# A change to a kernel

A Trainium2 kernel in Tile for eight cores. Each change is traced through the code before it is run; then its result is given, and at the end why.

## The inputs

From the reference program:

~~~python
kernel_name = 'mk_conv_seq_d2_conv_nchw512_0b164e'
~~~

The reference program's inputs, by name, type and shape, before any split over the cores:

~~~text
x: bfloat16 [8, 512, 32, 32]
L0_conv_gn_gamma: bfloat16 [512]
L0_conv_gn_beta: bfloat16 [512]
L0_conv_wq: bfloat16 [512, 512]
L0_conv_bq: bfloat16 [512]
L0_conv_wk: bfloat16 [512, 512]
L0_conv_bk: bfloat16 [512]
L0_conv_wv: bfloat16 [512, 512]
L0_conv_bv: bfloat16 [512]
L0_conv_wo: bfloat16 [512, 512]
L0_conv_bo: bfloat16 [512]
L0_conv_ln_gamma: bfloat16 [512]
L0_conv_ln_beta: bfloat16 [512]
L1_conv_gn_scale: bfloat16 [512]
L1_conv_gn_bias: bfloat16 [512]
L1_conv_qkv_w: bfloat16 [1536, 512]
L1_conv_qkv_b: bfloat16 [1536]
L1_conv_proj_w: bfloat16 [512, 512]
L1_conv_proj_b: bfloat16 [512]
~~~

## The kernel

This version passes the check below.

~~~python
from collections import deque
import concourse.bass as bass
from concourse import mybir
from concourse.kernels.custom_comms.operand import get_peer_info
from concourse.libnrt import PhysicalAddress, logical_to_physical_core_id
from concourse.masks import make_identity
BF = mybir.dt.bfloat16
F32 = mybir.dt.float32
ALU = mybir.AluOpType
AF = mybir.ActivationFunctionType
ENG = mybir.EngineType
P = 128
C = 512
T = 1024
NT = C // P
GROUPS = [list(range(8))]
def input_shard_spec():
    return {}
class Layer:
    pass
def kernel(tc, ins, outs):
    nc = tc.nc
    out = outs[0]
    with (
        tc.sbuf_pool(name="const", bufs=1) as const,
        tc.sbuf_pool(name="work", bufs=1) as work,
        tc.sbuf_pool(name="pp", bufs=6) as pp,
        tc.sbuf_pool(name="small", bufs=3) as small,
        tc.psum_pool(name="spool", bufs=3) as spool,
        tc.psum_pool(name="apool", bufs=1) as apool,
        tc.psum_pool(name="mpool", bufs=1) as mpool,
        tc.manual_schedule(engines={ENG.PE, ENG.Activation}),
    ):
        _emit(tc, nc, ins, out, const, work, pp, small, spool, apool, mpool)
def _emit(tc, nc, ins, out, const, work, pp, small, spool, apool, mpool):
    xb = work.tile([P, NT, T], BF, name="xb")
    pid = nc.sync.partition_id()
    xin = ins["x"].rearrange("b (ct p) h w -> b ct p (h w)", p=P)
    for ct in range(NT):
        nc.sync.dma_start(out=xb[:, ct, :], in_=xin[bass.ds(pid, 1), ct].rearrange("b p t -> (b p) t"))
    rows = [
        ("L0_conv_gn_gamma", 4), ("L0_conv_gn_beta", 4), ("L0_conv_bq", 4), ("L0_conv_bk", 4),
        ("L0_conv_bv", 4), ("L0_conv_ln_gamma", 4), ("L0_conv_ln_beta", 4),
        ("L1_conv_gn_scale", 4), ("L1_conv_gn_bias", 4), ("L1_conv_qkv_b", 12), ("L1_conv_proj_b", 4),
    ]
    ident = const.tile([P, P], BF, name="ident")
    make_identity(nc, ident[:])
    gmat = const.tile([P, 8, 16], F32, name="gmat")
    nc.gpsimd.memset(gmat[:], 1.0 / 16.0)
    nc.gpsimd.affine_select(out=gmat[:], in_=gmat[:], compare_op=ALU.is_ge, fill=0.0, base=0,
                            pattern=[[-16, 8], [0, 16]], channel_multiplier=1)
    nc.gpsimd.affine_select(out=gmat[:], in_=gmat[:], compare_op=ALU.is_ge, fill=0.0, base=15,
                            pattern=[[16, 8], [0, 16]], channel_multiplier=-1)
    nc.scalar.preload_act_table_set("natural_log_exp_and_others")
    nrow = sum(n for _, n in rows)
    vrows = [const.tile([16, P], BF, name="vrow0"), const.tile([nrow - 16, P], BF, name="vrow1")]
    col = {}
    r0 = 0
    for i, (name, n) in enumerate(rows):
        eng, part, off = (nc.scalar, vrows[0], 0) if i < 4 else (nc.gpsimd, vrows[1], 16)
        eng.dma_start(out=part[r0 - off:r0 - off + n, :], in_=ins[name].rearrange("(n p) -> n p", p=P))
        col[name] = r0
        r0 += n
    bo_row = const.tile([P, C], BF, name="bo_row")
    nc.vector.memset(bo_row[:], 0.0)
    nc.gpsimd.dma_start(out=bo_row[0:1, :], in_=ins["L0_conv_bo"].rearrange("(a n) -> a n", a=1))
    wsrc = [
        ("q0", ins["L0_conv_wq"][:, :]), ("k0", ins["L0_conv_wk"][:, :]),
        ("v0", ins["L0_conv_wv"][:, :]), ("o0", ins["L0_conv_wo"][:, :]),
        ("q1", ins["L1_conv_qkv_w"][0:C, :]), ("k1", ins["L1_conv_qkv_w"][C:2 * C, :]),
        ("v1", ins["L1_conv_qkv_w"][2 * C:3 * C, :]), ("o1", ins["L1_conv_proj_w"][:, :]),
    ]
    wn, wT = {}, {}
    for name, src in wsrc:
        wn[name] = work.tile([P, NT, C], BF, name="wn", bufs=4)
        nc.sync.dma_start(out=wn[name][:], in_=src.rearrange("(ot p) c -> p ot c", p=P))
        wT[name] = work.tile([P, NT, C], BF, name="wT_" + name)
    e0 = const.tile([P, P], BF, name="e0")
    nc.vector.memset(e0[:], 0.0)
    nc.vector.memset(e0[0:1, :], 1.0)
    cols = const.tile([P, nrow], F32, name="cols")
    def cvec(name, i):
        return cols[:, col[name] + i:col[name] + i + 1]
    def cvec4(name, off=0):
        return cols[:, col[name] + off:col[name] + off + 4]
    def ps_big(dt=F32):
        return spool.tile([P, 2, 512] if dt == F32 else [P, 4, 512], dt, name="S")
    def ps_misc(shape, dt=F32):
        return mpool.tile(shape, dt, name="m")
    def transpose_weight(name, evac):
        ps = ps_big(BF)
        for ct in range(NT):
            for ot in range(NT):
                nc.tensor.transpose(ps[:, ct, ot * P:(ot + 1) * P], wn[name][:, ot, ct * P:(ct + 1) * P], ident[:])
        evac(out=wT[name][:], in_=ps[:])
    def load_cols(part):
        c0, n = (0, 16) if part == 0 else (16, nrow - 16)
        psv = mpool.tile([P, n], BF, name="m")
        nc.tensor.transpose(psv[:], vrows[part][:], ident[0:n, 0:n])
        nc.vector.tensor_copy(out=cols[:, c0:c0 + n], in_=psv[:])
    def rsqrt(dst, src):
        lnv = small.tile([P, dst.shape[1]], F32, name="lnv", bufs=4)
        nc.scalar.activation(out=lnv[:], in_=src, func=AF.Ln)
        nc.scalar.activation(out=dst, in_=lnv[:], func=AF.Exp, scale=-0.5)
    def mean_e2(me, stats, ct, nchunk):
        mv = small.tile([P, 2], F32, name="mv", bufs=4)
        nc.vector.bn_aggr(out=mv[:], in_=stats[:, ct, 0:nchunk, :])
        nc.vector.tensor_copy(out=me[:, 0, ct:ct + 1], in_=mv[:, 0:1])
        nc.vector.scalar_tensor_tensor(out=me[:, 1, ct:ct + 1], in0=mv[:, 0:1], scalar=mv[:, 0:1], in1=mv[:, 1:2],
                                       op0=ALU.mult, op1=ALU.add)
    def group_norm(src, dst, me, gamma, beta):
        pg = mpool.tile([P, 2, NT], F32, name="m")
        nc.tensor.matmul(pg[:], gmat[:].rearrange("p a b -> p (a b)"), me[:], start=True, stop=True)
        gm = small.tile([P, 2, NT], F32, name="gm")
        nc.vector.tensor_copy(out=gm[:], in_=pg[:])
        m2 = small.tile([P, NT], F32, name="m2")
        nc.vector.tensor_tensor(out=m2[:], in0=gm[:, 0, :], in1=gm[:, 0, :], op=ALU.mult)
        ve = small.tile([P, NT], F32, name="ve")
        nc.vector.scalar_tensor_tensor(out=ve[:], in0=gm[:, 1, :], scalar=1e-5, in1=m2[:], op0=ALU.add, op1=ALU.subtract)
        rs = small.tile([P, NT], F32, name="rs")
        rsqrt(rs[:], ve[:])
        a = small.tile([P, NT], F32, name="ga")
        nc.vector.tensor_tensor(out=a[:], in0=rs[:], in1=gamma, op=ALU.mult)
        t = small.tile([P, NT], F32, name="gt")
        nc.vector.tensor_tensor(out=t[:], in0=gm[:, 0, :], in1=a[:], op=ALU.mult)
        b = small.tile([P, NT], F32, name="gb")
        nc.vector.tensor_tensor(out=b[:], in0=beta, in1=t[:], op=ALU.subtract)
        for ct in range(NT):
            nc.vector.tensor_scalar(out=dst[:, ct, :], in0=src[:, ct, :], scalar1=a[:, ct:ct + 1], scalar2=b[:, ct:ct + 1],
                                    op0=ALU.mult, op1=ALU.add)
    qt = work.tile([P, NT, T], BF, name="qt")
    kt = work.tile([P, NT, T], BF, name="kt")
    vx = work.tile([P, 8, 8, 65], BF, name="vx")
    nc.vector.memset(vx[:, :, :, 64:65], 1.0)
    ctxT = work.tile([P, NT, T], BF, name="ctxT")
    def run_layer(xn, w, biasq, biask, biasv, scale, on_range, tail, before_v):
        done = set()
        queue = deque()
        def gen_qk(dst, wt, bias, p, h):
            ps = ps_misc([P, 512])
            for ct in range(NT):
                nc.tensor.matmul(ps[:], wt[:, ct, p * P:(p + 1) * P], xn[:, ct, h * 512:(h + 1) * 512],
                                 start=ct == 0, stop=ct == NT - 1)
                if ct == NT - 1:
                    nc.vector.tensor_scalar(out=dst[:, p, h * 512:(h + 1) * 512], in0=ps[:], scalar1=bias(p), scalar2=None, op0=ALU.add)
                yield 1.0
        def lead_qk(dst, wt, bias, p, evac):
            ps = ps_big()
            for h in range(2):
                for ct in range(NT):
                    nc.tensor.matmul(ps[:, h, :], wt[:, ct, p * P:(p + 1) * P], xn[:, ct, h * 512:(h + 1) * 512],
                                     start=ct == 0, stop=ct == NT - 1)
            o = dst[:, p, :].rearrange("p (a b) -> p a b", a=2)
            if evac == 0:
                nc.vector.tensor_scalar(out=o, in0=ps[:], scalar1=bias(p), scalar2=None, op0=ALU.add)
            else:
                nc.scalar.activation(out=o, in_=ps[:], func=AF.Identity, bias=bias(p))
        def lead_v(k2, evac):
            ps = ps_big()
            for e in range(2):
                k = 2 * k2 + e
                for ct in range(NT):
                    nc.tensor.matmul(ps[:, e, :], xn[:, ct, k * P:(k + 1) * P], wT["v" + w][:, ct, :], start=ct == 0, stop=ct == NT - 1)
            o = vx[:, 2 * k2:2 * k2 + 2, :, 0:64]
            i = ps[:].rearrange("p e (h d) -> p e h d", d=64)
            if evac == 0:
                nc.vector.tensor_copy(out=o, in_=i)
            else:
                nc.scalar.copy(out=o, in_=i)
        def gen_ctxT(parts):
            ps = ps_misc([P, 2, 256], BF)
            for n, (ctx, p, q) in enumerate(parts):
                for j in range(2):
                    nc.tensor.transpose(ps[:, n, j * P:(j + 1) * P], ctx[:, 2 * j:2 * j + 2, :].rearrange("p a b -> p (a b)"), ident[:])
                    if n == len(parts) - 1 and j == 1:
                        for m, (_, pm, qm) in enumerate(parts):
                            nc.vector.tensor_scalar(out=ctxT[:, pm, qm * 256:(qm + 1) * 256], in0=ps[:, m, :], scalar1=biasv(pm),
                                                    scalar2=None, op0=ALU.add)
                    yield 0.25
        def push(key, gen):
            queue.append((key, gen))
        def step():
            key, gen = queue[0]
            try:
                return next(gen)
            except StopIteration:
                queue.popleft()
                done.add(key)
                return 0.0
        def need(key):
            while key not in done:
                assert queue, key
                step()
        def fill(budget):
            while queue and budget > 0:
                c = step()
                if c == 0.0:
                    break
                budget -= c
        lead_qk(qt, wT["q" + w], biasq, 0, 0)
        lead_qk(kt, wT["k" + w], biask, 0, 1)
        before_v()
        for k2 in range(4):
            lead_v(k2, k2 % 2)
        for h in range(2):
            done.update({("q", 0, h), ("k", 0, h)})
        for k in range(8):
            done.add(("v", k))
        for p in range(1, 4):
            push(("k", p, 0), gen_qk(kt, wT["k" + w], biask, p, 0))
            push(("k", p, 1), gen_qk(kt, wT["k" + w], biask, p, 1))
            push(("q", p, 0), gen_qk(qt, wT["q" + w], biasq, p, 0))
        for p in range(1, 4):
            push(("q", p, 1), gen_qk(qt, wT["q" + w], biasq, p, 1))
        jobs = [(p, q) for p in range(4) for q in range(2)]
        jobs += [(p, q) for q in range(2, 4) for p in range(4)]
        units = [(p, q, u) for p, q in jobs for u in range(4)]
        ptile = {}
        acc = {}
        pend = []
        def emit_s(i):
            p, q, u = units[i]
            need(("q", p, q // 2))
            need(("k", p, u // 2))
            s = ps_big()
            for e in range(2):
                for h in range(2):
                    k = 2 * u + e
                    nc.tensor.matmul(s[:, h, e * 256:(e + 1) * 256], kt[h * 64:(h + 1) * 64, p, k * P:(k + 1) * P],
                                     qt[h * 64:(h + 1) * 64, p, q * 256:(q + 1) * 256], start=True, stop=True,
                                     tile_position=(h * 64, 0), skip_group_check=True)
            pt = pp.tile([P, 2, 2, 256], BF, name="pt")
            nc.scalar.activation(out=pt[:].rearrange("p a b c -> p a (b c)"), in_=s[:], func=AF.Exp, scale=scale)
            ptile[i] = pt
        def emit_av(i):
            p, q, u = units[i]
            pt = ptile.pop(i)
            if u == 0:
                acc[0] = apool.tile([P, 4, 65], F32, name="acc")
            a = acc[0]
            for e in range(2):
                k = 2 * u + e
                need(("v", k))
                for j in range(4):
                    qc, h = j // 2, j % 2
                    nc.tensor.matmul(a[:, j, :], pt[:, h, e, qc * P:(qc + 1) * P], vx[:, k, 2 * p + h, :],
                                     start=(k == 0 and j == 0), stop=(k == 7), skip_group_check=True)
            if u == 3:
                r = small.tile([P, 4, 1], F32, name="r")
                nc.vector.reciprocal(out=r[:], in_=a[:, :, 64:65])
                ctx = small.tile([P, 4, 64], BF, name="ctx", bufs=10)
                nc.vector.tensor_tensor(out=ctx[:], in0=a[:, :, 0:64], in1=r[:].broadcast_to([P, 4, 64]), op=ALU.mult)
                pend.append((ctx, p, q))
                if len(pend) == 2 or (q == 3 and p >= 2):
                    push(("c", p, q), gen_ctxT(pend[:]))
                    pend.clear()
                if p == 3:
                    if q == 1:
                        on_range(push, 0, 512)
                    elif q == 2:
                        on_range(push, 512, 768)
        emit_s(0)
        emit_s(1)
        n = len(units)
        for g in range(n // 2):
            for i in (2 * g + 2, 2 * g + 3):
                if i < n:
                    emit_s(i)
            emit_av(2 * g)
            emit_av(2 * g + 1)
            if g < n // 2 - 2:
                fill(4.0)
            elif g == n // 2 - 2:
                while queue:
                    step()
                finish = tail()
        while queue:
            step()
        finish()
    stats0 = work.tile([P, NT, 2, 6], F32, name="stats0")
    me0 = work.tile([P, 2, NT], F32, name="me0")
    junk = work.tile([P, T], BF, name="junk")
    for ct in (0, 2):
        nc.scalar.activation(out=junk[:], in_=xb[:, ct, :], func=AF.Identity, scale=1.0 / T, accum_out=me0[:, 0, ct:ct + 1])
        nc.scalar.activation(out=junk[:], in_=xb[:, ct, :], func=AF.Square, scale=1.0 / 32.0, accum_out=me0[:, 1, ct:ct + 1])
    for ct in (1, 3):
        for j in range(2):
            nc.vector.bn_stats(out=stats0[:, ct, j, :], in_=xb[:, ct, j * 512:(j + 1) * 512])
        mean_e2(me0, stats0, ct, 2)
    load_cols(0)
    transpose_weight("q0", nc.scalar.copy)
    transpose_weight("k0", nc.vector.tensor_copy)
    xn = work.tile([P, NT, T], BF, name="xn")
    group_norm(xb, xn, me0, cvec4("L0_conv_gn_gamma"), cvec4("L0_conv_gn_beta"))
    xres = xb
    def before_v0():
        transpose_weight("v0", nc.scalar.copy)
        load_cols(1)
        transpose_weight("o0", nc.scalar.copy)
        for ct in range(NT):
            nc.gpsimd.tensor_scalar(out=xres[:, ct, :], in0=xb[:, ct, :], scalar1=cvec("L0_conv_ln_beta", ct), scalar2=None, op0=ALU.add)
    x1 = work.tile([P, NT, T], BF, name="x1")
    stats1 = work.tile([P, NT, 4, 6], F32, name="stats1")
    def ln_rows(ps, t, on_act=False):
        st = small.tile([P, 6], F32, name="lst")
        nc.vector.bn_stats(out=st[:], in_=ps)
        mv = small.tile([P, 2], F32, name="lmv")
        nc.vector.bn_aggr(out=mv[:], in_=st[:])
        ve = small.tile([P, 1], F32, name="lve")
        nc.vector.tensor_scalar(out=ve[:], in0=mv[:, 1:2], scalar1=1e-5, scalar2=None, op0=ALU.add)
        rs = small.tile([P, 1], F32, name="lrs")
        rsqrt(rs[:], ve[:])
        y = small.tile([P, 512], BF, name="ly", bufs=8)
        if on_act:
            nm = small.tile([P, 1], F32, name="lnm")
            nc.vector.tensor_scalar(out=nm[:], in0=mv[:, 0:1], scalar1=rs[:], scalar2=-1.0, op0=ALU.mult, op1=ALU.mult)
            nc.scalar.activation(out=y[:], in_=ps, func=AF.Identity, scale=rs[:], bias=nm[:])
        else:
            nc.vector.tensor_scalar(out=y[:], in0=ps, scalar1=mv[:, 0:1], scalar2=rs[:], op0=ALU.subtract, op1=ALU.mult)
        ys[t] = y
    def gen_proj0(t):
        ps = ps_misc([P, 512])
        for ct in range(NT):
            nc.tensor.matmul(ps[:], ctxT[:, ct, t * P:(t + 1) * P], wT["o0"][:, ct, :], start=ct == 0, stop=False)
            yield 1.0
        nc.tensor.matmul(ps[:], e0[:], bo_row[:], start=False, stop=True)
        ln_rows(ps[:], t)
        yield 1.0
    def tail0():
        ps = ps_big()
        for e in range(2):
            t = 6 + e
            nc.tensor.matmul(ps[:, e, :], e0[:], bo_row[:], start=True, stop=False)
            for ct in range(3):
                nc.tensor.matmul(ps[:, e, :], ctxT[:, ct, t * P:(t + 1) * P], wT["o0"][:, ct, :], start=False, stop=False)
        def finish():
            for e in range(2):
                t = 6 + e
                nc.tensor.matmul(ps[:, e, :], ctxT[:, 3, t * P:(t + 1) * P], wT["o0"][:, 3, :], start=False, stop=True)
            for name in ("q1", "k1"):
                transpose_weight(name, nc.scalar.copy)
            for e in range(2):
                ln_rows(ps[:, e, :], 6 + e, on_act=e == 0)
            for _ in gen_ln0(768, 1024):
                pass
        return finish
    ys = {}
    def gen_ln0(t0, t1):
        ps = ps_misc([P, NT, 256], BF)
        for ct in range(NT):
            for j in range(2):
                y = ys[t0 // P + j]
                nc.tensor.transpose(ps[:, ct, j * P:(j + 1) * P], y[:, ct * P:(ct + 1) * P], ident[:])
                if ct == NT - 1 and j == 1:
                    for c in range(NT):
                        nc.vector.scalar_tensor_tensor(out=x1[:, c, t0:t1], in0=ps[:, c, :], scalar=cvec("L0_conv_ln_gamma", c),
                                                       in1=xres[:, c, t0:t1], op0=ALU.mult, op1=ALU.add)
                    for c in range(NT):
                        nc.vector.bn_stats(out=stats1[:, c, t0 // 256, :], in_=x1[:, c, t0:t1])
                yield 0.25
    def on_range0(push, t0, t1):
        for a in range(t0, t1, 256):
            for t in range(a // P, a // P + 2):
                push(("p", t), gen_proj0(t))
            push(("l", a), gen_ln0(a, a + 256))
    run_layer(xn, "0", lambda p: cvec("L0_conv_bq", p), lambda p: cvec("L0_conv_bk", p), lambda p: cvec("L0_conv_bv", p),
              64.0 ** -0.25, on_range0, tail0, before_v0)
    transpose_weight("v1", nc.scalar.copy)
    xn1 = work.tile([P, NT, T], BF, name="xn")
    me1 = work.tile([P, 2, NT], F32, name="me1")
    for ct in range(NT):
        mean_e2(me1, stats1, ct, 4)
    group_norm(x1, xn1, me1, cvec4("L1_conv_gn_scale"), cvec4("L1_conv_gn_bias"))
    def before_v1():
        transpose_weight("o1", nc.vector.tensor_copy)
    ranges = [(0, 512), (512, 768), (768, 1024)]
    ov = out.rearrange("b (m p) h w -> b p m (h w)", p=P)
    def gen_proj1(o, m, t0, t1):
        ps = ps_misc([P, t1 - t0])
        for ct in range(NT):
            nc.tensor.matmul(ps[:], wT["o1"][:, ct, m * P:(m + 1) * P], ctxT[:, ct, t0:t1], start=ct == 0, stop=ct == NT - 1)
            if ct == NT - 1:
                nc.vector.scalar_tensor_tensor(out=o[:, m, :], in0=ps[:], scalar=cvec("L1_conv_proj_b", m),
                                               in1=x1[:, m, t0:t1], op0=ALU.add, op1=ALU.add)
                if m == 3:
                    gather(o, t0, t1)
            yield (t1 - t0) / 512.0
    every = {t0: work.tile([P, 7, NT, t1 - t0], BF, name=f"every{t0}") for t0, t1 in ranges}
    for t0, t1 in ranges:
        nc.gpsimd.memset(every[t0][:], 0.0)
    def chip_peer(arm, rank):
        node = arm.node_id_4
        return PhysicalAddress.from_phys(logical_to_physical_core_id(arm.logical - arm.logical % 8 + rank, node), node_id=node)
    with tc.collective(replica_groups=GROUPS, shared_outs=[every[t0][:] for t0, _ in ranges], sems=len(ranges)) as cc:
        def gather(o, t0, t1):
            i = ranges.index((t0, t1))
            for arm in tc.SwitchCoreId([ENG.Pool], n=256):
                rank = arm.logical % 8
                if rank == 0:
                    if i == 0:
                        cc.wait_entry_barrier(synchronizes=[every[a][:] for a, _ in ranges])
                    inc = sum(get_peer_info(chip_peer(arm, r), arm.pa).peer_dma_mask.bit_count() for r in range(1, 8))
                    cc.wait_inc(cc.sems[i], inc, acquire=[every[t0][:]])
                else:
                    to = get_peer_info(arm.pa, chip_peer(arm, 0))
                    cc.remote_dma(every[t0][:, rank - 1], o[:], remote_sem=cc.sems[i], pid=to.peer_pid,
                                  routing_id=to.peer_routing_id, dma_engine_mask=to.peer_dma_mask)
            nc.sync.dma_start(out=ov[0, :, :, t0:t1], in_=o[:])
            for b in range(1, 8):
                nc.sync.dma_start(out=ov[b, :, :, t0:t1], in_=every[t0][:, b - 1, :, :])
        def on_range1(push, t0, t1):
            o = work.tile([P, NT, t1 - t0], BF, name=f"o{t0}")
            for m in range(NT):
                push(("p", m, t0), gen_proj1(o, m, t0, t1))
        def tail1():
            t0, t1 = 768, 1024
            o = work.tile([P, NT, t1 - t0], BF, name=f"o{t0}")
            pb = ps_big()
            ps = pb[:].rearrange("p a (b c) -> p (a b) c", b=2)
            for ct in range(3):
                for m in range(NT):
                    nc.tensor.matmul(ps[:, m, :], wT["o1"][:, ct, m * P:(m + 1) * P], ctxT[:, ct, t0:t1],
                                     start=(ct == 0 and m % 2 == 0), stop=False, skip_group_check=True)
            def finish():
                for m in range(NT):
                    nc.tensor.matmul(ps[:, m, :], wT["o1"][:, 3, m * P:(m + 1) * P], ctxT[:, 3, t0:t1], start=False, stop=True,
                                     skip_group_check=True)
                for m in range(NT):
                    nc.vector.scalar_tensor_tensor(out=o[:, m, :], in0=ps[:, m, :], scalar=cvec("L1_conv_proj_b", m),
                                                   in1=x1[:, m, t0:t1], op0=ALU.add, op1=ALU.add)
                gather(o, t0, t1)
            return finish
        run_layer(xn1, "1", lambda p: cvec("L1_conv_qkv_b", p), lambda p: cvec("L1_conv_qkv_b", 4 + p),
                  lambda p: cvec("L1_conv_qkv_b", 8 + p), 0.125, on_range1, tail1, before_v1)
~~~

## The check

Each version is built for the chip and then run in the instruction-level simulator with its race detector on. The run must end, and the outputs must be finite and agree with the reference within bounds. A version can fail by a data race, a semaphore race, a deadlock, NaN or inf, wrong values, a read of memory that it has not written, or a refusal by the build. The simulator fills memory that was never written with NaN and refuses most reads of bytes that still belong to an earlier tile. Tile gives a tile its slot at its first write; tiles of one tag take their slots in the order in which the code first writes them, while other ready work may be reordered; a deadlock over slots is found when the kernel is built. The race detector takes semaphore waits and drains, with what follows from them, as order. Queue order serves between TensorE's matmuls and transposes, except in the row-tile case below; on another engine it does not order a compute instruction's write after an earlier compute instruction's read, whatever the distance. It also counts as data races, when nothing orders them, two engines on one PSUM bank and 32-partition quadrant, reads included; two matmuls from different row tiles of one tiling mode into one bank and quadrant; and two Pool instructions in which different Q7 cores both read or both write the same 16 partitions, the cores being counted from each operand's start partition. A wait on an engine's compute instruction covers its earlier compute instructions. Most reads of SBUF or PSUM bytes last written under another tensor's name are refused, padding included.

## Change 1, to the kernel above

~~~diff
--- before.py
+++ after.py
@@ -1,3 +1,4 @@
+import math
 from collections import deque
 import concourse.bass as bass
 from concourse import mybir
@@ -13,25 +14,167 @@
 C = 512
 T = 1024
 NT = C // P
+RMIN, RMAX = math.exp(-64.0), math.exp(40.0)
 GROUPS = [list(range(8))]
+def _rsqrt(nc, small, dst, src):
+    lnv = small.tile([P, dst.shape[1]], F32, name="lnv", bufs=4)
+    nc.scalar.activation(out=lnv[:], in_=src, func=AF.Ln)
+    nc.scalar.activation(out=dst, in_=lnv[:], func=AF.Exp, scale=-0.5)
+def _mean_e2(nc, small, me, stats, ct, nchunk):
+    mv = small.tile([P, 2], F32, name="mv", bufs=4)
+    nc.vector.bn_aggr(out=mv[:], in_=stats[:, ct, 0:nchunk, :])
+    nc.vector.tensor_copy(out=me[:, 0, ct:ct + 1], in_=mv[:, 0:1])
+    nc.vector.scalar_tensor_tensor(out=me[:, 1, ct:ct + 1], in0=mv[:, 0:1], scalar=mv[:, 0:1], in1=mv[:, 1:2],
+                                   op0=ALU.mult, op1=ALU.add)
+def _group_norm(nc, small, mpool, gmat, src, dst, me, gamma, beta):
+    pg = mpool.tile([P, 2, NT], F32, name="m")
+    nc.tensor.matmul(pg[:], gmat[:].rearrange("p a b -> p (a b)"), me[:], start=True, stop=True)
+    gm = small.tile([P, 2, NT], F32, name="gm")
+    nc.vector.tensor_copy(out=gm[:], in_=pg[:])
+    m2 = small.tile([P, NT], F32, name="m2")
+    nc.vector.tensor_tensor(out=m2[:], in0=gm[:, 0, :], in1=gm[:, 0, :], op=ALU.mult)
+    ve = small.tile([P, NT], F32, name="ve")
+    nc.vector.scalar_tensor_tensor(out=ve[:], in0=gm[:, 1, :], scalar=1e-5, in1=m2[:], op0=ALU.add, op1=ALU.subtract)
+    rs = small.tile([P, NT], F32, name="rs")
+    _rsqrt(nc, small, rs[:], ve[:])
+    a = small.tile([P, NT], F32, name="ga")
+    nc.vector.tensor_tensor(out=a[:], in0=rs[:], in1=gamma, op=ALU.mult)
+    t = small.tile([P, NT], F32, name="gt")
+    nc.vector.tensor_tensor(out=t[:], in0=gm[:, 0, :], in1=a[:], op=ALU.mult)
+    b = small.tile([P, NT], F32, name="gb")
+    nc.vector.tensor_tensor(out=b[:], in0=beta, in1=t[:], op=ALU.subtract)
+    for ct in range(NT):
+        nc.vector.tensor_scalar(out=dst[:, ct, :], in0=src[:, ct, :], scalar1=a[:, ct:ct + 1], scalar2=b[:, ct:ct + 1],
+                                op0=ALU.mult, op1=ALU.add)
 def input_shard_spec():
     return {}
-class Layer:
-    pass
 def kernel(tc, ins, outs):
     nc = tc.nc
     out = outs[0]
+    with tc.sbuf_pool(name="const", bufs=1) as const:
+        with (
+            tc.sbuf_pool(name="work", bufs=1) as work,
+            tc.sbuf_pool(name="pp", bufs=6) as pp,
+            tc.sbuf_pool(name="small", bufs=3) as small,
+            tc.psum_pool(name="spool", bufs=3) as spool,
+            tc.psum_pool(name="apool", bufs=1) as apool,
+            tc.psum_pool(name="mpool", bufs=1) as mpool,
+            tc.manual_schedule(engines={ENG.PE, ENG.Activation}),
+        ):
+            unsafe, shared = _emit(tc, nc, ins, out, const, work, pp, small, spool, apool, mpool)
+        flag = nc.values_load(unsafe[0:1, 0:1], min_val=0, max_val=1)
+        with tc.If(flag > 0):
+            _careful(tc, nc, ins, out, *shared)
+def _careful(tc, nc, ins, out, wT, cvec, cvec4, ident, gmat, e0, bo_row):
+    xin = ins["x"].rearrange("b (ct p) h w -> b p ct (h w)", p=P)
+    ov = out.rearrange("b (m p) h w -> b p m (h w)", p=P)
     with (
-        tc.sbuf_pool(name="const", bufs=1) as const,
-        tc.sbuf_pool(name="work", bufs=1) as work,
-        tc.sbuf_pool(name="pp", bufs=6) as pp,
-        tc.sbuf_pool(name="small", bufs=3) as small,
-        tc.psum_pool(name="spool", bufs=3) as spool,
-        tc.psum_pool(name="apool", bufs=1) as apool,
-        tc.psum_pool(name="mpool", bufs=1) as mpool,
-        tc.manual_schedule(engines={ENG.PE, ENG.Activation}),
+        tc.sbuf_pool(name="cwork", bufs=1) as work,
+        tc.sbuf_pool(name="csmall", bufs=2) as small,
+        tc.psum_pool(name="cs", bufs=2) as spool,
+        tc.psum_pool(name="ct", bufs=1) as tpool,
+        tc.psum_pool(name="ca", bufs=1) as apool,
+        tc.psum_pool(name="cm", bufs=1) as mpool,
+        tc.For_i(0, 8) as b,
     ):
-        _emit(tc, nc, ins, out, const, work, pp, small, spool, apool, mpool)
+        xb = work.tile([P, NT, T], BF, name="cxb")
+        nc.sync.dma_start(out=xb[:], in_=xin[bass.ds(b, 1)].rearrange("b p ct t -> (b p) ct t"))
+        x1 = work.tile([P, NT, T], BF, name="cx1")
+        xn = work.tile([P, NT, T], BF, name="cxn")
+        qt = work.tile([P, NT, T], BF, name="cqt")
+        kt = work.tile([P, NT, T], BF, name="ckt")
+        v = work.tile([P, 8, C], BF, name="cv")
+        ctxT = work.tile([P, NT, T], BF, name="cctxT")
+        o = work.tile([P, NT, T], BF, name="co")
+        def layer(src, w, gamma, beta, biasq, biask, biasv, scale):
+            stats = small.tile([P, NT, 2, 6], F32, name="cstats")
+            me = small.tile([P, 2, NT], F32, name="cme")
+            for ct in range(NT):
+                for j in range(2):
+                    nc.vector.bn_stats(out=stats[:, ct, j, :], in_=src[:, ct, j * 512:(j + 1) * 512])
+                _mean_e2(nc, small, me, stats, ct, 2)
+            _group_norm(nc, small, mpool, gmat, src, xn, me, gamma, beta)
+            for dst, name, bias in ((qt, "q", biasq), (kt, "k", biask)):
+                for p in range(NT):
+                    ps = spool.tile([P, T], F32, name="cS")
+                    for h in range(2):
+                        for ct in range(NT):
+                            nc.tensor.matmul(ps[:, h * 512:(h + 1) * 512], wT[name + w][:, ct, p * P:(p + 1) * P],
+                                             xn[:, ct, h * 512:(h + 1) * 512], start=ct == 0, stop=ct == NT - 1)
+                    nc.scalar.activation(out=dst[:, p, :], in_=ps[:], func=AF.Identity, bias=bias(p))
+            for k in range(8):
+                ps = mpool.tile([P, C], F32, name="m")
+                for ct in range(NT):
+                    nc.tensor.matmul(ps[:], xn[:, ct, k * P:(k + 1) * P], wT["v" + w][:, ct, :], start=ct == 0, stop=ct == NT - 1)
+                nc.vector.tensor_copy(out=v[:, k, :], in_=ps[:])
+            for t in range(8):
+                pc = apool.tile([P, 8, 64], F32, name="cA")
+                den = small.tile([P, 8, 1], F32, name="cden")
+                for hd in range(8):
+                    p, r = hd // 2, slice(hd % 2 * 64, hd % 2 * 64 + 64)
+                    ps = spool.tile([P, T], F32, name="cS")
+                    for h in range(2):
+                        nc.tensor.matmul(ps[:, h * 512:(h + 1) * 512], qt[r, p, t * P:(t + 1) * P], kt[r, p, h * 512:(h + 1) * 512],
+                                         start=True, stop=True, tile_position=(hd % 2 * 64, 0))
+                    mx = small.tile([P, 1], F32, name="cmx")
+                    nc.vector.tensor_reduce(out=mx[:], in_=ps[:], axis=mybir.AxisListType.X, op=ALU.max)
+                    nm = small.tile([P, 1], F32, name="cnm")
+                    nc.vector.tensor_scalar(out=nm[:], in0=mx[:], scalar1=-scale, scalar2=None, op0=ALU.mult)
+                    pr = small.tile([P, T], BF, name="cP")
+                    nc.scalar.activation(out=pr[:], in_=ps[:], func=AF.Exp, scale=scale, bias=nm[:], accum_out=den[:, hd, :])
+                    pt = tpool.tile([P, 8, P], BF, name="cT")
+                    for k in range(8):
+                        nc.tensor.transpose(pt[:, k, :], pr[:, k * P:(k + 1) * P], ident[:])
+                    prT = small.tile([P, 8, P], BF, name="cPT")
+                    nc.vector.tensor_copy(out=prT[:], in_=pt[:])
+                    for k in range(8):
+                        nc.tensor.matmul(pc[:, hd, :], prT[:, k, :], v[:, k, hd * 64:(hd + 1) * 64],
+                                         start=(k == 0 and hd == 0), stop=k == 7, skip_group_check=True)
+                rd = small.tile([P, 8, 1], F32, name="crd")
+                nc.vector.reciprocal(out=rd[:], in_=den[:])
+                ctx = small.tile([P, 8, 64], BF, name="cctx")
+                nc.vector.tensor_tensor(out=ctx[:], in0=pc[:], in1=rd[:].broadcast_to([P, 8, 64]), op=ALU.mult)
+                pt = mpool.tile([P, NT, P], BF, name="m")
+                for p in range(NT):
+                    nc.tensor.transpose(pt[:, p, :], ctx[:, 2 * p:2 * p + 2, :].rearrange("p a b -> p (a b)"), ident[:])
+                for p in range(NT):
+                    nc.vector.tensor_scalar(out=ctxT[:, p, t * P:(t + 1) * P], in0=pt[:, p, :], scalar1=biasv(p), scalar2=None, op0=ALU.add)
+        layer(xb, "0", cvec4("L0_conv_gn_gamma"), cvec4("L0_conv_gn_beta"), lambda p: cvec("L0_conv_bq", p),
+              lambda p: cvec("L0_conv_bk", p), lambda p: cvec("L0_conv_bv", p), 64.0 ** -0.25)
+        for ct in range(NT):
+            nc.vector.tensor_scalar(out=xb[:, ct, :], in0=xb[:, ct, :], scalar1=cvec("L0_conv_ln_beta", ct), scalar2=None, op0=ALU.add)
+        for t in range(8):
+            ps = mpool.tile([P, C], F32, name="m")
+            for ct in range(NT):
+                nc.tensor.matmul(ps[:], ctxT[:, ct, t * P:(t + 1) * P], wT["o0"][:, ct, :], start=ct == 0, stop=False)
+            nc.tensor.matmul(ps[:], e0[:], bo_row[:], start=False, stop=True)
+            y = small.tile([P, C], BF, name="cy")
+            st = small.tile([P, 6], F32, name="cst")
+            nc.vector.bn_stats(out=st[:], in_=ps[:])
+            mv = small.tile([P, 2], F32, name="cmv")
+            nc.vector.bn_aggr(out=mv[:], in_=st[:])
+            ve = small.tile([P, 1], F32, name="cve")
+            nc.vector.tensor_scalar(out=ve[:], in0=mv[:, 1:2], scalar1=1e-5, scalar2=None, op0=ALU.add)
+            rs = small.tile([P, 1], F32, name="crs")
+            _rsqrt(nc, small, rs[:], ve[:])
+            nc.vector.tensor_scalar(out=y[:], in0=ps[:], scalar1=mv[:, 0:1], scalar2=rs[:], op0=ALU.subtract, op1=ALU.mult)
+            pt = mpool.tile([P, NT, P], BF, name="m")
+            for ct in range(NT):
+                nc.tensor.transpose(pt[:, ct, :], y[:, ct * P:(ct + 1) * P], ident[:])
+            for ct in range(NT):
+                nc.vector.scalar_tensor_tensor(out=x1[:, ct, t * P:(t + 1) * P], in0=pt[:, ct, :], scalar=cvec("L0_conv_ln_gamma", ct),
+                                               in1=xb[:, ct, t * P:(t + 1) * P], op0=ALU.mult, op1=ALU.add)
+        layer(x1, "1", cvec4("L1_conv_gn_scale"), cvec4("L1_conv_gn_bias"), lambda p: cvec("L1_conv_qkv_b", p),
+              lambda p: cvec("L1_conv_qkv_b", 4 + p), lambda p: cvec("L1_conv_qkv_b", 8 + p), 0.125)
+        for m in range(NT):
+            for h in range(2):
+                ps = mpool.tile([P, C], F32, name="m")
+                for ct in range(NT):
+                    nc.tensor.matmul(ps[:], wT["o1"][:, ct, m * P:(m + 1) * P], ctxT[:, ct, h * 512:(h + 1) * 512],
+                                     start=ct == 0, stop=ct == NT - 1)
+                nc.vector.scalar_tensor_tensor(out=o[:, m, h * 512:(h + 1) * 512], in0=ps[:], scalar=cvec("L1_conv_proj_b", m),
+                                               in1=x1[:, m, h * 512:(h + 1) * 512], op0=ALU.add, op1=ALU.add)
+        nc.sync.dma_start(out=ov[bass.ds(b, 1)].rearrange("b p m t -> (b p) m t"), in_=o[:])
 def _emit(tc, nc, ins, out, const, work, pp, small, spool, apool, mpool):
     xb = work.tile([P, NT, T], BF, name="xb")
     pid = nc.sync.partition_id()
@@ -74,7 +217,7 @@
     for name, src in wsrc:
         wn[name] = work.tile([P, NT, C], BF, name="wn", bufs=4)
         nc.sync.dma_start(out=wn[name][:], in_=src.rearrange("(ot p) c -> p ot c", p=P))
-        wT[name] = work.tile([P, NT, C], BF, name="wT_" + name)
+        wT[name] = const.tile([P, NT, C], BF, name="wT_" + name)
     e0 = const.tile([P, P], BF, name="e0")
     nc.vector.memset(e0[:], 0.0)
     nc.vector.memset(e0[0:1, :], 1.0)
@@ -98,41 +241,12 @@
         psv = mpool.tile([P, n], BF, name="m")
         nc.tensor.transpose(psv[:], vrows[part][:], ident[0:n, 0:n])
         nc.vector.tensor_copy(out=cols[:, c0:c0 + n], in_=psv[:])
-    def rsqrt(dst, src):
-        lnv = small.tile([P, dst.shape[1]], F32, name="lnv", bufs=4)
-        nc.scalar.activation(out=lnv[:], in_=src, func=AF.Ln)
-        nc.scalar.activation(out=dst, in_=lnv[:], func=AF.Exp, scale=-0.5)
-    def mean_e2(me, stats, ct, nchunk):
-        mv = small.tile([P, 2], F32, name="mv", bufs=4)
-        nc.vector.bn_aggr(out=mv[:], in_=stats[:, ct, 0:nchunk, :])
-        nc.vector.tensor_copy(out=me[:, 0, ct:ct + 1], in_=mv[:, 0:1])
-        nc.vector.scalar_tensor_tensor(out=me[:, 1, ct:ct + 1], in0=mv[:, 0:1], scalar=mv[:, 0:1], in1=mv[:, 1:2],
-                                       op0=ALU.mult, op1=ALU.add)
-    def group_norm(src, dst, me, gamma, beta):
-        pg = mpool.tile([P, 2, NT], F32, name="m")
-        nc.tensor.matmul(pg[:], gmat[:].rearrange("p a b -> p (a b)"), me[:], start=True, stop=True)
-        gm = small.tile([P, 2, NT], F32, name="gm")
-        nc.vector.tensor_copy(out=gm[:], in_=pg[:])
-        m2 = small.tile([P, NT], F32, name="m2")
-        nc.vector.tensor_tensor(out=m2[:], in0=gm[:, 0, :], in1=gm[:, 0, :], op=ALU.mult)
-        ve = small.tile([P, NT], F32, name="ve")
-        nc.vector.scalar_tensor_tensor(out=ve[:], in0=gm[:, 1, :], scalar=1e-5, in1=m2[:], op0=ALU.add, op1=ALU.subtract)
-        rs = small.tile([P, NT], F32, name="rs")
-        rsqrt(rs[:], ve[:])
-        a = small.tile([P, NT], F32, name="ga")
-        nc.vector.tensor_tensor(out=a[:], in0=rs[:], in1=gamma, op=ALU.mult)
-        t = small.tile([P, NT], F32, name="gt")
-        nc.vector.tensor_tensor(out=t[:], in0=gm[:, 0, :], in1=a[:], op=ALU.mult)
-        b = small.tile([P, NT], F32, name="gb")
-        nc.vector.tensor_tensor(out=b[:], in0=beta, in1=t[:], op=ALU.subtract)
-        for ct in range(NT):
-            nc.vector.tensor_scalar(out=dst[:, ct, :], in0=src[:, ct, :], scalar1=a[:, ct:ct + 1], scalar2=b[:, ct:ct + 1],
-                                    op0=ALU.mult, op1=ALU.add)
     qt = work.tile([P, NT, T], BF, name="qt")
     kt = work.tile([P, NT, T], BF, name="kt")
     vx = work.tile([P, 8, 8, 65], BF, name="vx")
     nc.vector.memset(vx[:, :, :, 64:65], 1.0)
     ctxT = work.tile([P, NT, T], BF, name="ctxT")
+    rall = work.tile([P, 2, 16, 4], F32, name="rall")
     def run_layer(xn, w, biasq, biask, biasv, scale, on_range, tail, before_v):
         done = set()
         queue = deque()
@@ -246,10 +360,11 @@
                     nc.tensor.matmul(a[:, j, :], pt[:, h, e, qc * P:(qc + 1) * P], vx[:, k, 2 * p + h, :],
                                      start=(k == 0 and j == 0), stop=(k == 7), skip_group_check=True)
             if u == 3:
-                r = small.tile([P, 4, 1], F32, name="r")
-                nc.vector.reciprocal(out=r[:], in_=a[:, :, 64:65])
+                n = jobs.index((p, q))
+                r = rall[:, int(w), n, :].rearrange("p (a b) -> p a b", b=1)
+                nc.vector.reciprocal(out=r, in_=a[:, :, 64:65])
                 ctx = small.tile([P, 4, 64], BF, name="ctx", bufs=10)
-                nc.vector.tensor_tensor(out=ctx[:], in0=a[:, :, 0:64], in1=r[:].broadcast_to([P, 4, 64]), op=ALU.mult)
+                nc.vector.tensor_tensor(out=ctx[:], in0=a[:, :, 0:64], in1=r.broadcast_to([P, 4, 64]), op=ALU.mult)
                 pend.append((ctx, p, q))
                 if len(pend) == 2 or (q == 3 and p >= 2):
                     push(("c", p, q), gen_ctxT(pend[:]))
@@ -286,12 +401,12 @@
     for ct in (1, 3):
         for j in range(2):
             nc.vector.bn_stats(out=stats0[:, ct, j, :], in_=xb[:, ct, j * 512:(j + 1) * 512])
-        mean_e2(me0, stats0, ct, 2)
+        _mean_e2(nc, small, me0, stats0, ct, 2)
     load_cols(0)
     transpose_weight("q0", nc.scalar.copy)
     transpose_weight("k0", nc.vector.tensor_copy)
     xn = work.tile([P, NT, T], BF, name="xn")
-    group_norm(xb, xn, me0, cvec4("L0_conv_gn_gamma"), cvec4("L0_conv_gn_beta"))
+    _group_norm(nc, small, mpool, gmat, xb, xn, me0, cvec4("L0_conv_gn_gamma"), cvec4("L0_conv_gn_beta"))
     xres = xb
     def before_v0():
         transpose_weight("v0", nc.scalar.copy)
@@ -309,7 +424,7 @@
         ve = small.tile([P, 1], F32, name="lve")
         nc.vector.tensor_scalar(out=ve[:], in0=mv[:, 1:2], scalar1=1e-5, scalar2=None, op0=ALU.add)
         rs = small.tile([P, 1], F32, name="lrs")
-        rsqrt(rs[:], ve[:])
+        _rsqrt(nc, small, rs[:], ve[:])
         y = small.tile([P, 512], BF, name="ly", bufs=8)
         if on_act:
             nm = small.tile([P, 1], F32, name="lnm")
@@ -369,8 +484,8 @@
     xn1 = work.tile([P, NT, T], BF, name="xn")
     me1 = work.tile([P, 2, NT], F32, name="me1")
     for ct in range(NT):
-        mean_e2(me1, stats1, ct, 4)
-    group_norm(x1, xn1, me1, cvec4("L1_conv_gn_scale"), cvec4("L1_conv_gn_bias"))
+        _mean_e2(nc, small, me1, stats1, ct, 4)
+    _group_norm(nc, small, mpool, gmat, x1, xn1, me1, cvec4("L1_conv_gn_scale"), cvec4("L1_conv_gn_bias"))
     def before_v1():
         transpose_weight("o1", nc.vector.tensor_copy)
     ranges = [(0, 512), (512, 768), (768, 1024)]
@@ -380,14 +495,41 @@
         for ct in range(NT):
             nc.tensor.matmul(ps[:], wT["o1"][:, ct, m * P:(m + 1) * P], ctxT[:, ct, t0:t1], start=ct == 0, stop=ct == NT - 1)
             if ct == NT - 1:
-                nc.vector.scalar_tensor_tensor(out=o[:, m, :], in0=ps[:], scalar=cvec("L1_conv_proj_b", m),
+                nc.vector.scalar_tensor_tensor(out=tokens(o, t0, t1)[:, m, :], in0=ps[:], scalar=cvec("L1_conv_proj_b", m),
                                                in1=x1[:, m, t0:t1], op0=ALU.add, op1=ALU.add)
                 if m == 3:
                     gather(o, t0, t1)
             yield (t1 - t0) / 512.0
-    every = {t0: work.tile([P, 7, NT, t1 - t0], BF, name=f"every{t0}") for t0, t1 in ranges}
+    tlast = ranges[-1][0]
+    def width(t0, t1):
+        return NT * (t1 - t0) + (2 if t0 == tlast else 0)
+    def tokens(t, t0, t1):
+        return t[:, 0:NT * (t1 - t0)].rearrange("p (m t) -> p m t", m=NT)
+    every = {t0: work.tile([P, 7, width(t0, t1)], BF, name=f"every{t0}") for t0, t1 in ranges}
+    ones = const.tile([P, 1], F32, name="ones")
+    nc.vector.memset(ones[:], 1.0)
+    unsafe = const.tile([1, 1], mybir.dt.int32, name="unsafe")
+    def own_flag(o):
+        hi = small.tile([P, 1], F32, name="rhi")
+        lo = small.tile([P, 1], F32, name="rlo")
+        nc.vector.tensor_reduce(out=hi[:], in_=rall[:].rearrange("p a b c -> p (a b c)"), axis=mybir.AxisListType.X, op=ALU.max)
+        nc.vector.tensor_reduce(out=lo[:], in_=rall[:].rearrange("p a b c -> p (a b c)"), axis=mybir.AxisListType.X, op=ALU.min)
+        ok = small.tile([P, 1], F32, name="rok")
+        nc.vector.tensor_scalar(out=ok[:], in0=hi[:], scalar1=RMAX, scalar2=None, op0=ALU.is_le)
+        n = o.shape[1]
+        nc.vector.scalar_tensor_tensor(out=o[:, n - 2:n], in0=lo[:].broadcast_to([P, 2]), scalar=RMIN, in1=ok[:].broadcast_to([P, 2]),
+                                       op0=ALU.is_ge, op1=ALU.mult)
+    def all_flags(o):
+        n = o.shape[1]
+        ok7 = small.tile([P, 1], F32, name="ok7")
+        nc.vector.tensor_reduce(out=ok7[:], in_=every[tlast][:, :, n - 1], axis=mybir.AxisListType.X, op=ALU.min)
+        ok8 = small.tile([P, 1], F32, name="ok8")
+        nc.vector.tensor_tensor(out=ok8[:], in0=ok7[:], in1=o[:, n - 1:n], op=ALU.mult)
+        ps = mpool.tile([1, 1], F32, name="m")
+        nc.tensor.matmul(ps[:], ok8[:], ones[:], start=True, stop=True)
+        nc.vector.tensor_scalar(out=unsafe[:], in0=ps[:], scalar1=127.5, scalar2=None, op0=ALU.is_lt)
     for t0, t1 in ranges:
-        nc.gpsimd.memset(every[t0][:], 0.0)
+        nc.gpsimd.memset(every[t0][:], 1.0)
     def chip_peer(arm, rank):
         node = arm.node_id_4
         return PhysicalAddress.from_phys(logical_to_physical_core_id(arm.logical - arm.logical % 8 + rank, node), node_id=node)
@@ -403,18 +545,18 @@
                     cc.wait_inc(cc.sems[i], inc, acquire=[every[t0][:]])
                 else:
                     to = get_peer_info(arm.pa, chip_peer(arm, 0))
-                    cc.remote_dma(every[t0][:, rank - 1], o[:], remote_sem=cc.sems[i], pid=to.peer_pid,
+                    cc.remote_dma(every[t0][:, rank - 1, :], o[:], remote_sem=cc.sems[i], pid=to.peer_pid,
                                   routing_id=to.peer_routing_id, dma_engine_mask=to.peer_dma_mask)
-            nc.sync.dma_start(out=ov[0, :, :, t0:t1], in_=o[:])
+            nc.sync.dma_start(out=ov[0, :, :, t0:t1], in_=tokens(o, t0, t1))
             for b in range(1, 8):
-                nc.sync.dma_start(out=ov[b, :, :, t0:t1], in_=every[t0][:, b - 1, :, :])
+                nc.sync.dma_start(out=ov[b, :, :, t0:t1], in_=tokens(every[t0][:, b - 1, :], t0, t1))
         def on_range1(push, t0, t1):
-            o = work.tile([P, NT, t1 - t0], BF, name=f"o{t0}")
+            o = work.tile([P, width(t0, t1)], BF, name=f"o{t0}")
             for m in range(NT):
                 push(("p", m, t0), gen_proj1(o, m, t0, t1))
         def tail1():
             t0, t1 = 768, 1024
-            o = work.tile([P, NT, t1 - t0], BF, name=f"o{t0}")
+            o = work.tile([P, width(t0, t1)], BF, name=f"o{t0}")
             pb = ps_big()
             ps = pb[:].rearrange("p a (b c) -> p (a b) c", b=2)
             for ct in range(3):
@@ -426,9 +568,12 @@
                     nc.tensor.matmul(ps[:, m, :], wT["o1"][:, 3, m * P:(m + 1) * P], ctxT[:, 3, t0:t1], start=False, stop=True,
                                      skip_group_check=True)
                 for m in range(NT):
-                    nc.vector.scalar_tensor_tensor(out=o[:, m, :], in0=ps[:, m, :], scalar=cvec("L1_conv_proj_b", m),
+                    nc.vector.scalar_tensor_tensor(out=tokens(o, t0, t1)[:, m, :], in0=ps[:, m, :], scalar=cvec("L1_conv_proj_b", m),
                                                    in1=x1[:, m, t0:t1], op0=ALU.add, op1=ALU.add)
+                own_flag(o)
                 gather(o, t0, t1)
+                all_flags(o)
             return finish
         run_layer(xn1, "1", lambda p: cvec("L1_conv_qkv_b", p), lambda p: cvec("L1_conv_qkv_b", 4 + p),
                   lambda p: cvec("L1_conv_qkv_b", 8 + p), 0.125, on_range1, tail1, before_v1)
+    return unsafe, (wT, cvec, cvec4, ident, gmat, e0, bo_row)
~~~

### Trace

1. Hunks in order.
 - `RMIN, RMAX` are added, and `_rsqrt`, `_mean_e2`, `_group_norm` become module functions with explicit pools.
 - `kernel` nests the pools: `const` stays outside, the rest close, then `values_load` of `unsafe` and `tc.If(flag > 0)` around `_careful`.
 - `_careful` is new: pools `cwork`, `csmall`, `cs`, `ct`, `ca`, `cm`, and a `For_i(0, 8)`.
 - `wT` moves from `work` to `const`.
 - Tag `r` is replaced by slices of the new `rall` [128, 2, 16, 4] F32.
 - `o` and `every` become flat, with two extra columns in the range at 768.
 - `ones`, `unsafe`, `own_flag`, `all_flags` are added; the memset of `every` writes 1.0 instead of 0.0.
 - `remote_dma`, the output DMAs and the last adds go through `tokens` or flat slices. `_emit` returns `unsafe` and the shared tiles.

2. Moved helpers. `_group_norm` takes `nc, small, mpool, gmat, src, dst, me, gamma, beta`; the call passes `nc, small, mpool, gmat, xb, xn, me0, ...` in that order, and layer 1 passes `x1, xn1, me1`. `_mean_e2(nc, small, me0, stats0, ct, 2)` matches as well. The body text, tags and `bufs` are unchanged, so the emission order in the main path is unchanged there.

3. `rall`. Does `n = jobs.index((p, q))` overwrite the `n = len(units)` used by the group loop? The assignment is inside `emit_av`, so it is local; the outer `n` stays 64. The job list holds 4*2 + 2*4 = 16 pairs with none repeated: (0,0) is index 0, (3,1) is 7, (0,2) is 8, (3,3) is 15. `int(w)` is 0 or 1. Each slice is [128, 4], rearranged to [128, 4, 1], which matches `a[:, :, 64:65]`, and `broadcast_to([P, 4, 64])` starts from that shape.

4. Is all of `rall` written before `own_flag` reads all 128 columns? The last unit, 63, has u = 3 and is emitted at g = 31. `tail()` runs at g = 30 but only returns `finish`; `finish()` runs after the loop. By then 2*16*4 = 128 columns have been written by VectorE under the name `rall`. The reduces are VectorE reads of VectorE writes. The Trainium skill says on its VectorE page that the pipeline drain does not make a same-engine read-after-write safe; Tile tracks that dependency and emits the wait. No column is left as NaN.

5. `own_flag` operands. `hi`, `lo`, `ok` are F32 [128, 1] in SBUF. The last instruction has two SBUF inputs broadcast to [128, 2], both starting at partition 0, so the quadrant rule is kept. exp(-64) is about 1.6e-28, a normal fp32, and exp(40) about 2.4e17. The output is bf16 1.0 or 0.0, exact, in columns 1024 and 1025 of `o`.

6. Padding of `o`. Width for (768, 1024) is 4*256 + 2 = 1026. `tokens` covers 0:1024 in four adds of 256; `own_flag` covers the rest before `gather(o, t0, t1)`. The `remote_dma` of `o[:]` thus reads no unwritten byte. For (0, 512) the width is 2048 and for (512, 768) it is 1024, both wholly covered by m = 0..3. Destination `every[t0][:, rank - 1, :]` has the same [128, width]; rank 1 writes row 0 and rank 7 row 6. `tokens(every[t0][:, b - 1, :], t0, t1)` for b = 1 and b = 7 uses rows 0 and 6.

7. Semaphores. One DMA per rank and range remains, with the same `inc` and `cc.sems[i]`. The memset changes only its value and stays before the `wait_entry_barrier(synchronizes=...)`. No increment or wait is added.

8. `all_flags` reads `every[tlast][:, :, 1025]`, [128, 7], on VectorE. Can it race the arriving remote writes? It is emitted after `gather`, whose rank 0 arm does `cc.wait_inc(cc.sems[i], inc, acquire=[every[t0][:]])`; the acquire is the access of `every` that Tile orders the VectorE read behind, and the output DMAs rest on that too. On ranks 1 to 7 nobody writes there remotely, so the 1.0 from the memset is read and the local flag decides. That closes the race.

9. The flag matmul. `ok8` [128, 1] F32 stationary, `ones` [128, 1] F32 moving, output [1, 1] F32 in the `m` bank, `start=True`. `ones` is set by a VectorE memset. VectorE then reads one PSUM input and writes int32 in SBUF, which is allowed. The sum is 128 when every flag is 1, so `is_lt` 127.5 gives 0. In the manual order of TensorE this is the last instruction of the main part, so nothing queued behind it can be what Pool or VectorE needs. The slot of `m` is free since the evacuation of every earlier `m` tile precedes it, the last being that of `gen_ctxT`. No cycle.

10. Will the flag be 0? r is one over a sum of 1024 exponentials. It fails only for a sum above e^64 or below e^-40; neither is suggested by a kernel that passes without subtracting a maximum on these inputs. The inputs are not printed, so this rests on likelihood; if set, the careful path must also be right.

11. SBUF space. `wT` only changes pool in the main part: 8*4096 bytes either way. Growth is `rall` 512, wider `every` and `o` about 64, and seven small tags about 550, less `r` about 96, near 1 KiB. The sum: about 143 KiB `work`, 12 KiB `pp`, 15 KiB `small`, 35 KiB `const`, some 201 KiB against 208, 7 KiB clear. In `_careful`, eight tiles of 8 KiB plus `const` are far below.

12. PSUM in `_careful`: `cS` 4 KiB times 2 is 4 banks, `cT` 8*128*2 = 2 KiB is 1, `cA` 1, `m` 1, in all 7 of 8. The main pools close beforehand.

13. Slots and names in `_careful`. `cols`, `ident`, `gmat`, `e0`, `bo_row`, `wT` are all `const`, still alive. For t: `pc` is first written at hd = 0 and read by `ctx` before the next t; `m` goes V for 8 trips, then `pt`; each is evacuated before the next first write. In the norm loop `ps` (`m`) is released by `y`, and only then is `pt` (`m`) written from `y`. No tile waits on a later one. `den` gets all eight columns before its reciprocal.

14. Row tiles there: hd even uses rows 0 to 63, hd odd 64 to 127, each into its own two-bank `cS`; the reuse at hd + 2 is the same row tile, and across t the readers on VectorE and ScalarE must finish first. `pc` accumulates with `start` only at k = 0 and hd = 0; other columns find cleared bits and overwrite, as the Trainium skill describes for disjoint columns of one bank.

15. Control flow. `values_load` reads `unsafe` after the pools close; `unsafe` is written by VectorE under that name. How `values_load`, `tc.If` and a two-argument `For_i` are built is not printed, so a refusal there cannot be excluded from these lines.

16. Weighing: no fault was traced. The riskiest new access is the VectorE read of `every[tlast]` in `all_flags`, closed by `cc.wait_inc(..., acquire=[every[t0][:]])`. The remaining doubt is the build of the conditional loop. A pass is forecast.

Verdict before the run: it passes the check (chance of passing: 77 in 100).

### Result

The version passed the check.

## Why change 1 passed

A near version read memory that it had not written, or went out of bounds:

~~~text
concourse.bass_interp.WorkerFailure: Worker process crashed during simulation: 1 (exit code 1), 2 (exit code 1), 3 (exit code 1), 4 (exit code 1), 5 (exit code 1), 6 (exit code 1), 7 (exit code 1), 8 (exit code 1)
Worker 1 raised RuntimeError: Attempt to read data for sbuf tensor rall_183 (id: 34) accessed memory that's partially uninitialized
(The other workers' errors are in this exception's `raised`, and on stderr.)
~~~

From that version to this one:

~~~diff
--- before.py
+++ after.py
@@ -247,5 +247,5 @@
     nc.vector.memset(vx[:, :, :, 64:65], 1.0)
     ctxT = work.tile([P, NT, T], BF, name="ctxT")
-    rall = work.tile([P, 2, 32, 4], F32, name="rall")
+    rall = work.tile([P, 2, 16, 4], F32, name="rall")
     def run_layer(xn, w, biasq, biask, biasv, scale, on_range, tail, before_v):
         done = set()
~~~

The place where this could most easily break is `own_flag`, which reduces the whole of `rall[:]` twice, so every byte must have been written. The pass rests on the shape `[P, 2, 16, 4]`: 2 × 16 × 4 = 128 fp32 columns. `jobs` holds 4·2 + 2·4 = 16 distinct pairs. At each u == 3, `nc.vector.reciprocal(out=r, ...)` fills the four columns at `rall[:, int(w), n, :]`, with n from 0 to 15 and w 0 or 1. That makes 32 writes of four columns, 128 in all. `own_flag(o)` is called in layer 1's `finish()`, after unit 63.

The near version differs only in `[P, 2, 32, 4]`: 256 columns, of which n = 16 to 31 are never written in either layer. Its message names `rall_183` as "partially uninitialized", which fits the 128 unwritten columns; the reading instruction is not named, likely the first `tensor_reduce`.

The deciding rule, that most reads of memory never written are refused, comes from the check and the message. The read of the peers' flags in `all_flags` is held by `acquire=[every[t0][:]]`: the declaration itself holds no engine, but later reads of that buffer wait for the count.

On a chip. No chip run of this version is shown, and a pass in the simulator leaves that open.

The trace in hindsight. Step 4 decided it: 2*16*4 = 128 columns, all written before `finish()`; step 3 supplied the 16 indices. Step 8 closed the remote read correctly. Step 4 is loose where it says that `tail()` "only returns `finish`": `tail1` also emits twelve matmuls at g = 30, but `own_flag(o)` is inside `finish()`, so the conclusion stands.

Step 11 is false at "about 143 KiB `work`": the tiles sum to 142,624 bytes, about 139 KiB before padding. With 12, 15 and 35 that gives the stated 201, whereas 143 would give 205.

Step 10 is a guess, since the inputs are not printed. Step 15 rests on left-out lines; the pass settles that `values_load`, `tc.If` and `For_i` build. It does not show whether the branch was taken, so it does not vouch for the numbers that `_careful` computes.

To carry over. When per-job results are collected in one tile that is later reduced whole, compare the tile's size with the number of distinct indices written, and check that the last write comes before the reduce.
